# A change to a kernel

A Trainium2 kernel in raw Bass. Each change is traced through the code before it is run; then its result is given, and at the end why.

## The inputs

From the reference program:

~~~python
kernel_name = 'mk_seq_postln_d1_jaxref_r4_b9f589'
~~~

The reference program's inputs, by name, type and shape:

~~~text
L0_attn_x: float32 [4, 1024, 256]
L0_attn_W_in: float32 [1024, 256]
L0_attn_conv_w: float32 [512, 1, 4]
L0_attn_conv_b: float32 [512]
L0_attn_W_x: float32 [33, 512]
L0_attn_W_dt: float32 [512, 1]
L0_attn_b_dt: float32 [512]
L0_attn_A_log: float32 [16]
L0_attn_D: float32 [512]
L0_attn_W_out: float32 [256, 512]
L0_ffn_router_w: float32 [8, 256]
L0_ffn_expert_w1: float32 [8, 1024, 256]
L0_ffn_expert_b1: float32 [8, 1024]
L0_ffn_expert_w2: float32 [8, 256, 1024]
L0_ffn_expert_b2: float32 [8, 256]
~~~

## The kernel

This version passes the check below. Parts that the changes do not touch are left out, as marked.

~~~python
from contextlib import ExitStack
import numpy as np
import concourse.bass as bass
from concourse import mybir
ALU = mybir.AluOpType
ACT = mybir.ActivationFunctionType
AXX = mybir.AxisListType.X
F32 = mybir.dt.float32
I32 = mybir.dt.int32
U32 = mybir.dt.uint32
F32R = mybir.dt.float32r
P = 128
SEQS, SEQ, DIM = 4, 1024, 256
INNER, STATE, TAPS = 512, 16, 4
FF, EXPERTS, TOPK = 1024, 8, 2
TOKENS = SEQS * SEQ
T = 512
BLOCKS = TOKENS // T
KC = DIM // P
EC = INNER // P
TT = T // P
# ... lines 22 to 28 left out
H_RING = 5
C_RING = 3
PARTS_RING = 3
# ... lines 32 to 38 stand in the diff
def hold(eng, held):
    eng.sem_inc(held, 1)
def setup(nc, d, t):
# ... lines 42 to 62 stand in the diff
            nc.gpsimd.memset(t.before[:], 1.0).then_inc(pool_done, 1)
            nc.gpsimd.memset(t.ones[:], 1.0).then_inc(pool_done, 1)
            nc.gpsimd.memset(t.minus_half[:], -0.5).then_inc(pool_done, 1)
            nc.gpsimd.iota(t.iota_e[:], pattern=[[1, EXPERTS]], base=0, channel_multiplier=0).then_inc(pool_done, 1)
            nc.gpsimd.iota(t.token2[:].rearrange("p b j -> p (b j)"), pattern=[[TOPK * P, BLOCKS * TT]], base=0,
# ... lines 68 to 70 left out
                                    pattern=[[-1, P]], channel_multiplier=1).then_inc(pool_done, 1)
            nc.gpsimd.affine_select(out=t.before[:], in_=t.before[:], compare_op=ALU.is_gt, fill=0.0, base=0,
# ... lines 73 to 78 stand in the diff
        def _(dve):
            dve.wait_ge(pool_done, 8)
            nc.vector.tensor_copy(t.iota_ef[:], t.iota_e[:])
            nc.vector.tensor_scalar(t.base[:], t.iota_e[:], float(REGION), None, ALU.mult)
BANK_OF = {"turn0": 0, "turn1": 1, "logits": 0, "ssm": 1, "yt0": 0, "yt1": 0, "z": 1, "yt2": 0, "yt3": 0,
           "out0": 0, "ranks": 1, "out1": 1, "btok": 0, "in0": 0, "in1": 1, "ut0": 0, "ut1": 1, "ut2": 0, "ut3": 1,
           "in2": 0, "in3": 1}
BLOCK_OF = {**{u: -2 for u in ("turn0", "turn1", "logits", "ranks")},
            **{u: -1 for u in ("yt0", "yt1", "yt2", "yt3", "out0", "out1")},
            **{u: 1 for u in ("ssm", "btok", "z", "ut0", "ut1", "ut2", "ut3")},
            **{u: 2 for u in ("in0", "in1", "in2", "in3")}}
EARLY_BANK = {**{f"in{c}": 2 + c for c in range(4)}, **{f"ut{j}": 2 + j for j in range(4)}}
BANKS = 6
def bank_of(use, b):
    return EARLY_BANK[use] if b == 0 and use in EARLY_BANK else BANK_OF[use]
def bank_counts():
    fills, count = [0] * BANKS, {}
    for i in range(-2, BLOCKS + 2):
        for u in BANK_OF:
            b = i + BLOCK_OF[u]
            if 0 <= b < BLOCKS:
                fills[bank_of(u, b)] += 1
                count[u, b] = fills[bank_of(u, b)]
    return count
def mamba(nc, d, t):
    with ExitStack() as ctx:
        def sb(name, shape, dt=F32):
            return ctx.enter_context(nc.sbuf_tensor(name, shape, dt))
        def ps(name, shape):
            return ctx.enter_context(nc.psum_tensor(name, shape, F32))
        def sem(name):
            return ctx.enter_context(nc.semaphore(name))
        x_t = t.x_t
        xc = sb("xc", [P, 2, EC, T])
        dt = sb("dt", [P, 2, EC, T])
        y_u = sb("y_u", [P, EC, T])
        tmp = sb("tmp", [P, EC, T])
        u_tok = sb("u_tok", [P, TT, INNER])
        pre = sb("pre", [P, EC, T])
        ssm = sb("ssm", [2 * STATE + 1, T])
        b_tok = sb("b_tok", [P, 2, TT, STATE])
        cut = [0]
        def view(*shape):
            size = int(np.prod(shape))
            at, cut[0] = cut[0], cut[0] + size
            assert cut[0] <= t.arena.shape[1]
            names = "abcd"[:len(shape)]
            return t.arena[:, at:at + size].rearrange(
                f"p ({' '.join(names)}) -> p {' '.join(names)}", **dict(zip(names, shape)))
# ... lines 128 to 133 stand in the diff
        carry = sb("carry", [P, STATE, EC])
        halo = sb("halo", [P, EC, TAPS - 1])
# ... lines 136 to 179 left out
        assert cut[0] <= 2 * EC * T
        y_ps = ps("y_ps", [P, TT, INNER])
        d_ps = ps("d_ps", [P, 2, T])
        m_ps = ps("m_ps", [P, 2, T])
# ... lines 184 to 187 left out
        m_filled = [sem(f"m_filled{k}") for k in range(BANKS)]
        m_freed = [sem(f"m_freed{k}") for k in range(BANKS)]
        xp_done = sem("xp_done")
        tap_done = sem("tap_done")
# ... lines 192 to 197 stand in the diff
        scaled = sem("scaled")
        turned_in = sem("turned_in")
# ... lines 200 to 218 left out
        exp_done = sem("exp_done")
# ... lines 220 to 228 left out
        tails_stored = sem("tails_stored")
        raw_loaded = [sem(f"raw_loaded{k}") for k in range(PARTS_RING)]
# ... lines 231 to 244 stand in the diff
                return len(PIECE_STEPS) * i + PIECE_STEPS.index(n)
# ... lines 246 to 251 stand in the diff
        count = bank_counts()
        def bank(use, b):
            at = bank_of(use, b)
            return m_ps[:, at, :] if at < 2 else y_ps[:, at - 2, :]
        def wait_bank(eng, use, b):
            if count[use, b] > 1:
                eng.wait_ge(m_freed[bank_of(use, b)], count[use, b] - 1)
        def wait_filled(eng, use, b):
            eng.wait_ge(m_filled[bank_of(use, b)], count[use, b])
        def wait_freed(eng, use, b):
            eng.wait_ge(m_freed[bank_of(use, b)], count[use, b])
# ... lines 263 to 267 left out
        def store_tails(eng, experts):
            eng.wait_ge(tails_known, 1)
            for e in experts:
                row = eng.value_load(t.tail_at[0:1, e:e + 1], min_val=0, max_val=EXPERTS * REGION)
                eng.dma_start(d.rows[bass.ds(row, P), :], tail_row[:]).then_inc(tails_stored, 16)
        @block.sync
        def _(sp):
# ... lines 275 to 298 left out
            def step(i, scans, front, early, back, place):
                f, r, rp = i + 1, i - 1, (i - 1) % 2
                for n in range(STATE):
# ... lines 302 to 307 left out
                    if i == BLOCKS and n == 0:
                        sp.wait_ge(turned_in, EC * STEPS)
                        sp.wait_ge(scan_done, EC * STEPS)
                        hold(sp, held_sp)
                        for m in range(W_LOADS):
# ... lines 313 to 318 stand in the diff
                        for m in range(W_LOADS, W_RING * W_LOADS):
                            load_own(m)
                    if n == 4 and back:
                        if place:
                            wait_filled(sp, "logits", i - 2)
                            hold(sp, held_sp)
                        sp.dma_start(x_tok, d.x_tok[r]).then_inc(xtok_loaded, 16)
                    if n == 5 and front:
                        wait_freed(sp, "ssm", f)
                        hold(sp, held_sp)
                        sp.dma_start(d.bc[f], ssm[STATE:2 * STATE, :]).then_inc(bc_stored, 16)
                    if n == 7 and early and scans:
                        sp.wait_ge(gates_done, i + 1)
                        hold(sp, held_sp)
                        sp.dma_start(x_t[:, i % 2], d.x_t[i + 2]).then_inc(xt_loaded, 16)
                    if n == 15 and back:
# ... lines 335 to 342 stand in the diff
            for k in range(2):
                sp.wait_ge(x1_stored[k], 16 * BLOCKS // 2)
# ... lines 345 to 347 left out
        def _(pe):
            def step(i, scans, front, early, back, place):
                f, r, e, p = i + 1, i - 1, i + 2, i - 2
                def drive(n, c):
                    g = STATE * i + n
                    if c == 0:
                        pe.wait_ge(scaled, TT * (g + 1))
# ... lines 355 to 384 left out
                def in_projection(c, k):
                    if c == 0 and k == 0:
                        if e == 0:
                            pe.wait_ge(t.first_loaded, 16 * FIRST_LOADS)
                        elif e == 1:
                            pe.wait_ge(t.rest_loaded, 16 * REST_LOADS)
                        else:
                            pe.wait_ge(xt_loaded, 16 * (e - 1))
                    if k == 0:
                        wait_bank(pe, f"in{c}", e)
                    last = nc.tensor.matmul(bank(f"in{c}", e), t.w_in[:, k, c * P:(c + 1) * P], x_t[:, e % 2, k, :],
                                            start=(k == 0), stop=(k == KC - 1))
                    if k == KC - 1:
                        last.then_inc(m_filled[bank_of(f"in{c}", e)], 1)
                def ssm_projection(c):
                    if c == 0:
                        wait_bank(pe, "ssm", f)
                        pe.wait_ge(t.rest_loaded, 16 * REST_LOADS)
                        pe.wait_ge(silu_done, f + 1)
                    last = nc.tensor.matmul(bank("ssm", f)[0:2 * STATE + 1], t.w_x[:, c, :], xc[:, f % 2, c, :],
                                            start=(c == 0), stop=(c == EC - 1))
                    if c == EC - 1:
                        last.then_inc(m_filled[bank_of("ssm", f)], 1)
                def turn_b():
                    wait_bank(pe, "btok", f)
                    wait_freed(pe, "ssm", f)
                    for j in range(TT):
                        last = nc.tensor.transpose(bank("btok", f)[:, j * STATE:(j + 1) * STATE],
                                                   ssm[0:STATE, j * P:(j + 1) * P], t.ident[0:STATE, 0:STATE])
                    last.then_inc(m_filled[bank_of("btok", f)], 1)
                def spread_z():
                    wait_bank(pe, "z", f)
                    nc.tensor.matmul(bank("z", f), t.ones[2 * STATE:2 * STATE + 1, :],
                                     ssm[2 * STATE:2 * STATE + 1, :], start=True, stop=True)\
                        .then_inc(m_filled[bank_of("z", f)], 1)
                def turn_u(j):
                    use = f"ut{j}"
                    wait_bank(pe, use, f)
                    if j == 0:
                        pe.wait_ge(u_done, f + 1)
                    for c in range(EC):
                        last = nc.tensor.transpose(bank(use, f)[:, c * P:(c + 1) * P], y_u[:, c, j * P:(j + 1) * P],
                                                   t.ident[:])
                    last.then_inc(m_filled[bank_of(use, f)], 1)
                def turn_y(c):
# ... lines 430 to 436 left out
                    last.then_inc(m_filled[bank_of(use, r)], 1)
                def out_projection(half, lo, hi):
# ... lines 439 to 447 left out
                    if hi == 2 * EC:
                        last.then_inc(m_filled[bank_of(use, r)], 1)
                def turn(half):
# ... lines 451 to 458 left out
                    last.then_inc(m_filled[bank_of(use, p)], 1)
                def logits():
# ... lines 461 to 467 left out
                    last.then_inc(m_filled[bank_of("logits", p)], 1)
                def ranks():
                    wait_bank(pe, "ranks", p)
                    pe.wait_ge(member_done, p + 1)
                    flat = member[:].rearrange("p j e -> p (j e)")
                    dst = bank("ranks", p)
# ... lines 474 to 480 left out
                    last.then_inc(m_filled[bank_of("ranks", p)], 1)
                def between(n, q):
# ... lines 483 to 493 left out
                    if back:
# ... lines 495 to 499 left out
                            turn_y(2)
                        if at == (6, 1):
                            turn_y(3)
                    if front and at == (5, 0):
                        spread_z()
                    if scans:
                        gates = ((4, 2), (4, 3), (5, 1), (5, 2), (5, 3), (6, 0), (6, 2), (6, 3))
                        if at in gates:
                            gate(*divmod(gates.index(at), KC))
                        skips = ((10, 2), (12, 0), (13, 0), (13, 2))
# ... lines 510 to 514 left out
                    if place and at == (7, 2):
                        ranks()
                    if back and n in (9, 10):
                        m = 4 * (n - 9) + q
                        out_projection(1, m, m + 1)
                    if front and at == (9, 2):
                        turn_b()
# ... lines 522 to 529 stand in the diff
                        if at == (13, 3):
                            turn_u(1)
                        if at in ((14, 0), (14, 1)):
                            turn_u(2 + q)
                    if early:
                        if at in ((14, 3), (15, 0)):
                            in_projection(2, 0 if n == 14 else 1)
                        if at in ((15, 1), (15, 2)):
                            in_projection(3, q - 1)
# ... lines 539 to 553 left out
        def _(act):
            def scale(g):
                b, n = divmod(g, STATE)
                if n == 0:
                    wait_freed(act, "btok", b)
                    for j in range(TT):
                        wait_freed(act, f"ut{j}", b)
                if g >= U_RING:
                    act.wait_ge(turned_in, 4 * (g - U_RING) + 4)
# ... lines 563 to 568 stand in the diff
                    act.wait_ge(dt_done, 2 * b + 2)
                    if b == 0:
                        act.wait_ge(exp_done, 2)
                if g >= D_RING:
                    act.wait_ge(scan_done, 4 * (g - D_RING) + 4)
                nc.scalar.activation(decay[:, g % D_RING], dt[:, b % 2], ACT.Exp, scale=t.neg_a[:, n:n + 1])\
                    .then_inc(decay_done, 1)
            def high_part(k):
# ... lines 577 to 582 stand in the diff
            def step(i, scans, front, early, back, place):
                f, r, e, p = i + 1, i - 1, i + 2, i - 2
                def xp_out(c):
                    use = f"in{c}"
                    wait_filled(act, use, e)
                    if c == 0:
                        if e == 0:
                            act.wait_ge(t.taps_loaded, 16 * TAP_LOADS)
                        else:
                            act.wait_ge(dt_done, 2 * e)
                    if e % 2 == 0:
                        nc.scalar.copy(halo[:, c, :], bank(use, e)[:, T - TAPS + 1:T])
                    nc.scalar.activation(pre[:, c, :], bank(use, e), ACT.Identity,
                                         bias=t.conv_b[:, c:c + 1], scale=t.conv_w[:, c, TAPS - 1:TAPS])\
                        .then_inc(xp_done, 1)
                def silu():
                    wait_freed(act, "in2", f)
                    wait_freed(act, "in3", f)
                    if f % 2 == 1:
                        act.wait_ge(halo_chain, 6 * (f // 2) + 6)
                    if f >= 2:
                        act.wait_ge(sum_done, STATE * (f - 2) + STATE)
                    nc.scalar.activation(xc[:, f % 2], pre[:], ACT.Silu).then_inc(silu_done, 1)
# ... lines 606 to 608 left out
                def ssm_out():
                    wait_filled(act, "ssm", f)
                    if f >= 1:
                        act.wait_ge(bc_stored, 16 * f)
                    nc.scalar.copy(ssm[:], bank("ssm", f)[0:2 * STATE + 1]).then_inc(m_freed[bank_of("ssm", f)], 1)
                def yt_out(c):
                    use = f"yt{c}"
                    wait_filled(act, use, r)
                    nc.scalar.copy(tmp[:, c, :], bank(use, r)).then_inc(m_freed[bank_of(use, r)], 1)
                def btok_out():
                    wait_filled(act, "btok", f)
                    nc.scalar.copy(b_tok[:, f % 2].rearrange("p j n -> p (j n)"), bank("btok", f)[:, 0:TT * STATE])\
                        .then_inc(m_freed[bank_of("btok", f)], 1)
                def z_parts(c):
                    if c == 0:
                        wait_filled(act, "z", f)
                        act.wait_ge(silu_done, f + 1)
# ... lines 626 to 631 stand in the diff
                        last.then_inc(m_freed[bank_of("z", f)], 1)
                def soft_tail():
                    act.wait_ge(z_read, EC * (f + 1))
                    nc.scalar.activation(pre[:], pre[:], ACT.Exp, scale=-1.0).then_inc(ln_done, 1)
                    act.wait_ge(ln_done, 2 * f + 1)
                    nc.scalar.activation(pre[:], pre[:], ACT.Ln, bias=t.ones[:, 0:1]).then_inc(ln_done, 1)
                def normed():
                    act.wait_ge(rstd_done, 4 * (r + 1))
                    for j in range(TT):
                        nc.scalar.activation(xrow[:, r % 2, j, 0:DIM], xrow[:, r % 2, j, 0:DIM], ACT.Identity,
                                             bias=shift[:, j:j + 1], scale=rstd[:, j:j + 1]).then_inc(x1_done, 1)
                def ut_out(j):
                    use = f"ut{j}"
                    wait_filled(act, use, f)
                    if f >= 1:
                        act.wait_ge(scaled, TT * STATE * f)
                    nc.scalar.copy(u_tok[:, j, :], bank(use, f)).then_inc(m_freed[bank_of(use, f)], 1)
                def turned_out(half):
                    use = f"turn{half}"
                    wait_filled(act, use, p)
                    nc.scalar.copy(x1_t[:, 2 * half:2 * half + 2].rearrange("p j k q -> p (j k q)"), bank(use, p))\
                        .then_inc(m_freed[bank_of(use, p)], 1)
# ... lines 654 to 659 stand in the diff
                        y_silu()
                    if front:
                        if n == 2:
                            silu()
                        if n == 4:
                            ssm_out()
                        if n == 7:
                            soft_tail()
                        if n == 14:
                            ut_out(2)
                            ut_out(3)
# ... lines 671 to 694 left out
                    if front and n == 9:
                        btok_out()
                    if early and n in (11, 12):
                        xp_out(n - 11)
                    if front and n == 13:
                        ut_out(0)
                        ut_out(1)
                    if back and n == 14:
                        normed()
# ... lines 704 to 711 stand in the diff
        def _(dve):
            def step(i, scans, front, early, back, place):
                f, r, e, p, par, rp = i + 1, i - 1, i + 2, i - 2, i % 2, (i - 1) % 2
                def scan(n, c):
# ... lines 716 to 721 stand in the diff
                    if i % 2 == 1 and c % 2 == 0:
                        dve.wait_ge(carried, 2 * STATE * (i // 2) + 2 * n + c // 2 + 1)
                    nc.vector.tensor_tensor_scan(h[:, g % H_RING, c, :], decay[:, g % D_RING, c, :], d_ps[:, c % 2, :],
                                                 0.0 if i % 2 == 0 else carry[:, n, c:c + 1], ALU.mult, ALU.add)\
                        .then_inc(scan_done, 1)
                def tap(b, c, k):
# ... lines 728 to 732 left out
                    col = TAPS - 1 - k
                    ins = nc.vector.scalar_tensor_tensor(out=pre[:, c, k:], in0=bank(use, b)[:, 0:T - k],
# ... lines 735 to 744 stand in the diff
                    dve.wait_ge(dt_done, 2 * f + half + 1)
                    lo, hi = 2 * half, 2 * half + 2
                    last = nc.vector.tensor_tensor(y_u[:, lo:hi], dt[:, f % 2, lo:hi], xc[:, f % 2, lo:hi], ALU.mult)
                    if half == 1:
                        last.then_inc(u_done, 1)
                def residual(half):
# ... lines 751 to 757 left out
                    nc.vector.tensor_tensor(xrow[:, rp, 2 * half:2 * half + 2, 0:DIM],
                                            bank(use, r).rearrange("p (j n) -> p j n", n=DIM),
                                            x_tok[:, 2 * half:2 * half + 2, :], ALU.add)\
                        .then_inc(m_freed[bank_of(use, r)], 1)
# ... lines 762 to 772 left out
                def router_pick():
# ... lines 774 to 777 left out
                    nc.vector.tensor_copy(logit[:].rearrange("p j e -> p (j e)"),
                                          bank("logits", p)[:, 0:TT * EXPERTS])\
                        .then_inc(m_freed[bank_of("logits", p)], 1)
# ... lines 781 to 801 left out
                def router_sum():
                    dve.wait_ge(ex_done, p + 1)
                    nc.vector.tensor_reduce(total[:], ex[:], AXX, ALU.add).then_inc(summed, 1)
# ... lines 805 to 807 left out
                def router_rank():
                    wait_filled(dve, "ranks", p)
                    counts = bank("ranks", p)
                    nc.vector.tensor_tensor(
                        rank[:], counts[:, 0:TT * EXPERTS].rearrange("p (j e) -> p j e", e=EXPERTS),
                        t.base[:].unsqueeze(1).broadcast_to([P, TT, EXPERTS]), ALU.add).then_inc(ranked, 1)
                    dve.wait_ge(ranked, p + 1)
                    nc.vector.tensor_tensor(t.base[:], t.base[:], counts[:, TT * EXPERTS:(TT + 1) * EXPERTS],
                                            ALU.add).then_inc(m_freed[bank_of("ranks", p)], 1)
                def router_place():
                    dve.wait_ge(spread, p + 1)
                    nc.vector.tensor_reduce(rk[:], onehot[:], AXX, ALU.add).then_inc(pos_done, 1)
# ... lines 820 to 822 left out
                def own_low(m):
                    dve.wait_ge(w_high, m + 1)
                    nc.vector.tensor_tensor(own_weights(m, 1).bitcast(F32R), own_weights(m, 1), own_weights(m, 0),
                                            ALU.subtract).then_inc(w_low, 1)
                def diagonals():
# ... lines 828 to 835 stand in the diff
                        if scans:
                            scan(n, q)
# ... lines 838 to 844 left out
                        if front:
                            if n == 0 and q < 3:
                                tap(f, 2, q + 1)
                            if at in ((0, 3), (1, 0), (1, 1)):
# ... lines 849 to 856 stand in the diff
                            if at == (3, 0):
                                router_pick()
# ... lines 859 to 866 left out
                        if early:
# ... lines 868 to 876 left out
            def tables():
# ... lines 878 to 884 left out
                dve.wait_ge(w_low, W_RING * W_LOADS)
# ... lines 886 to 922 left out
        def _(pool):
            def times_c(g, half):
                b, n = divmod(g, STATE)
                pool.wait_ge(scan_done, 4 * g + 2 * half + 2)
                lo, hi = 2 * half, 2 * half + 2
                if b % 2 == 0:
                    nc.gpsimd.tensor_copy(carry[:, n, lo:hi].unsqueeze(2), h[:, g % H_RING, lo:hi, T - 1:T])\
# ... lines 930 to 933 left out
                nc.gpsimd.tensor_tensor(h[:, g % H_RING, lo:hi, :], h[:, g % H_RING, lo:hi, :],
                                        c_row[:, g % C_RING:g % C_RING + 1, :].broadcast_to([P, 2, T]), ALU.mult)\
                    .then_inc(hc_done, 1)
            def low_part(k):
                pool.wait_ge(high_done, k + 1)
# ... lines 939 to 944 stand in the diff
                    pool.wait_ge(weighed, b + 1)
                    pool.wait_ge(x1_done, TT * (b + 1))
                    hold(pool, held_pool)
                for c in range(TOPK):
                    pool.indirect_dma_start(
                        out=d.rows, out_offset=bass.IndirectOffsetOnAxis(ap=pos[:, b % 2, j, c:c + 1], axis=0),
                        in_=xrow[:, b % 2, j, :], in_offset=None).then_inc(rows_sent[b % 2], 16)
            def step(i, scans, front, early, back, place):
                f, r, e, p, rp = i + 1, i - 1, i + 2, i - 2, (i - 1) % 2
                def halo_sums():
                    pool.wait_ge(xp_done, EC * e)
                    links = 6 * (e // 2)
                    def taps(k):
                        return halo[:, :, TAPS - 1 - k:], t.conv_w[:, :, TAPS - 1 - k:TAPS - k]
                    src, w = taps(3)
                    nc.gpsimd.tensor_tensor(halo_sum[:], src, w.broadcast_to([P, EC, 3]), ALU.mult)\
                        .then_inc(halo_chain, 1)
                    for k in (2, 1):
                        src, w = taps(k)
# ... lines 964 to 967 left out
                        nc.gpsimd.tensor_tensor(halo_sum[:, :, 0:k], halo_sum[:, :, 0:k], halo_term[:, :, 0:k],
                                                ALU.add).then_inc(halo_chain, 1)
# ... lines 970 to 975 left out
                def rstds():
                    pool.wait_ge(norm_chain, r + 1)
                    nc.gpsimd.tensor_scalar(var[:, TT:], mv[:, :, 0], -1.0, None, ALU.mult).then_inc(rstd_done, 1)
                    nc.gpsimd.tensor_scalar(var[:, 0:TT], mv[:, :, 1], EPS, None, ALU.add).then_inc(rstd_done, 1)
# ... lines 980 to 982 left out
                    nc.gpsimd.tensor_tensor(shift[:], var[:, TT:], rstd[:], ALU.mult).then_inc(rstd_done, 1)
# ... lines 984 to 987 left out
                def router_shift():
                    nc.gpsimd.tensor_tensor(ex[:], top[:], top[:, :, 0:1].broadcast_to([P, TT, EXPERTS]),
                                            ALU.subtract).then_inc(shifted, 1)
                def router_den():
                    pool.wait_ge(summed, 4 * p + 1)
                    nc.gpsimd.tensor_scalar(den[:], total[:], 1e-9, None, ALU.mult).then_inc(summed, 1)
                    for k in range(TOPK):
                        pool.wait_ge(summed, 4 * p + 2 + k)
                        nc.gpsimd.tensor_tensor(den[:], den[:], ex[:, :, k], ALU.add).then_inc(summed, 1)
# ... lines 997 to 1001 left out
                def router_spread():
                    pool.wait_ge(ranked, p + 1)
                    nc.gpsimd.tensor_tensor(onehot[:], onehot[:], rank[:].unsqueeze(2)
                                            .broadcast_to([P, TT, TOPK, EXPERTS]), ALU.mult).then_inc(spread, 1)
                def sent():
                    pool.wait_ge(rows_sent[rp], 16 * TT * TOPK * ((i - 3) // 2 + 1))
                    pool.sem_inc(xrow_free, 1)
# ... lines 1009 to 1013 left out
                for n in range(STATE):
# ... lines 1015 to 1037 left out
                    if back and r >= 2 and n == 5:
                        sent()
# ... lines 1040 to 1045 stand in the diff
def experts(nc, d, t):
    with ExitStack() as ctx:
        def sb(name, shape, dt=F32):
            return ctx.enter_context(nc.sbuf_tensor(name, shape, dt))
        def ps(name, shape):
            return ctx.enter_context(nc.psum_tensor(name, shape, F32))
        def sem(name):
            return ctx.enter_context(nc.semaphore(name))
        b1 = sb("b1", [P, EXPERTS, FF])
        b2 = sb("b2", [P, EXPERTS, DIM])
        FC = FF // P
# ... lines 1057 to 1088 left out
        held_sp, held_pool = sem("held_sp2"), sem("held_pool2")
# ... lines 1090 to 1095 left out
        def _(sp):
            def load_expert(e):
# ... lines 1098 to 1100 left out
                for m in range(loads):
                    lo, hi = m * PIECES // W_LOADS, (m + 1) * PIECES // W_LOADS
                    sp.wait_ge(w_loaded[e], 16 * (m + 2))
                    sp.dma_start(t.w[:, e % W_RING, lo:hi].rearrange("p q h n -> p q (h n)"),
                                 d.parts[e, lo:hi].rearrange("q p h n -> p q (h n)")).then_inc(w_loaded[e], 16)
                sp.wait_ge(w_loaded[e], 16 * (loads + 2))
                sp.sem_inc(w_ready, 1)
# ... lines 1108 to 1121 left out
        def _(pool):
            pool.sem_inc(y_free, Y_RING)
            def load_x(s, k):
# ... lines 1125 to 1129 left out
                pool.dma_start(xg[:, k], d.rows[bass.ds(row, P), :]).then_inc(x_loaded[k], 16)
            for s in range(X_RING):
                load_x(s, s)
            def send(s, k):
                if not isinstance(s, int) or s >= Y_RING:
                    pool.wait_ge(y_sent[k], (16 // Y_RING) * (s - k))
                    pool.sem_inc(y_free, 1)
# ... lines 1137 to 1154 left out
        def _(act):
            def read_xt(s, k):
# ... lines 1157 to 1159 left out
                nc.scalar.copy(xg_t[:, k, 0].rearrange("p k q -> p (k q)"), xt_ps[:, 0:KC * P]).then_inc(x_high, 1)
            def gelu(s):
                for g in range(2):
# ... lines 1163 to 1165 left out
                    lo, hi = g * FC // 2, (g + 1) * FC // 2
                    nc.scalar.activation(h_t[:, lo:hi, :], ht_ps[:, lo:hi, :], ACT.Gelu).then_inc(gelu_done, 1)
                    act.wait_ge(gelu_done, 2 * s + g + 1)
                    nc.scalar.copy(h_parts[:, 0, lo:hi, :], h_t[:, lo:hi, :]).then_inc(h_high, 1)
# ... lines 1170 to 1183 left out
        def _(pe):
# ... lines 1185 to 1240 left out
            pe.sem_inc(y_ps_done, 1)
# ... lines 1242 to 1257 left out
        def _(dve):
            def tag(s, x):
# ... lines 1260 to 1274 left out
                nc.vector.scalar_tensor_tensor(out=tags[:, k, 3:4], in0=xg[:, x, DIM + 2:DIM + 3],
                                               scalar=tags[:, k, 1:2], in1=tags[:, k, 2:3], op0=ALU.mult,
                                               op1=ALU.add).then_inc(tag_chain, 1)
            def expert_of(s):
                return dve.value_load(t.slot_ei[0:1, bass.ds(s, 1)], min_val=0, max_val=EXPERTS - 1)
            def bias_h(s, e):
                for g in range(2):
# ... lines 1282 to 1284 left out
                    nc.vector.tensor_tensor(h[:, g * HALF:(g + 1) * HALF], h_ps[:, g, :],
                                            b1[:, bass.ds(e, 1), g * HALF:(g + 1) * HALF].squeeze(1),
                                            ALU.add).then_inc(h_done, 1)
# ... lines 1288 to 1292 left out
            def h_rest(s):
                for g in range(2):
                    dve.wait_ge(h_high, 2 * s + g + 1)
                    lo, hi = g * FC // 2, (g + 1) * FC // 2
                    nc.vector.tensor_tensor(h_parts[:, 1, lo:hi, :], h_t[:, lo:hi, :],
                                            h_parts[:, 0, lo:hi, :].bitcast(F32), ALU.subtract).then_inc(h_low, 1)
# ... lines 1299 to 1328 left out
def combine(nc, d, t):
    with ExitStack() as ctx:
# ... lines 1331 to 1338 left out
        rstd = ctx.enter_context(nc.sbuf_tensor("c_rstd", [P, B, 2, G], F32))
        sem = lambda name: ctx.enter_context(nc.semaphore(name))
# ... lines 1341 to 1356 left out
        def _(pool):
            def add(m):
# ... lines 1359 to 1400 left out
        def _(act):
            for m in range(N):
                b = m % B
                act.wait_ge(rstd_done, 2 * m + 2)
                for g in range(G):
                    nc.scalar.activation(o[:, b, g, :], o[:, b, g, :], ACT.Identity, bias=rstd[:, b, 1, g:g + 1],
                                         scale=rstd[:, b, 0, g:g + 1]).then_inc(o_done, 1)
# ... lines 1408 to 1413 left out
def build(nc, d):
    assert EXPERTS == BLOCKS and PIECES == STATE and PW == DIM
    d.bc = nc.dram_tensor("c_rows", [BLOCKS, STATE, T], F32, kind="Internal").ap()
    d.parts = nc.dram_tensor("weight_parts", [EXPERTS, PIECES, P, 2, PW], F32, kind="Internal").ap()
# ... lines 1418 to 1421 left out
    with ExitStack() as ctx:
        def sb(name, shape, dt=F32):
            return ctx.enter_context(nc.sbuf_tensor(name, shape, dt))
        t.ident = sb("ident", [P, P])
        t.before = sb("before", [P, P])
        t.ones = sb("ones", [P, P])
# ... lines 1428 to 1441 left out
        with ExitStack() as phase:
            def sb(name, shape, dt=F32):
                return phase.enter_context(nc.sbuf_tensor(name, shape, dt))
            t.w_in = sb("w_in", [P, KC, 2 * INNER])
# ... lines 1446 to 1448 left out
            t.w_dt = sb("w_dt", [P, EC])
            t.b_dt = sb("b_dt", [P, EC])
            t.neg_a = sb("neg_a", [P, STATE])
            t.d_col = sb("d_col", [P, EC])
# ... lines 1453 to 1455 left out
            t.x_t = sb("x_t", [P, 2, KC, T])
            t.first_loaded = phase.enter_context(nc.semaphore("first_loaded"))
            t.taps_loaded = phase.enter_context(nc.semaphore("taps_loaded"))
            t.rest_loaded = phase.enter_context(nc.semaphore("rest_loaded"))
# ... lines 1460 to 1464 left out
def kernel(L0_attn_x, L0_attn_W_in, L0_attn_conv_w, L0_attn_conv_b, L0_attn_W_x, L0_attn_W_dt, L0_attn_b_dt,
# ... lines 1466 to 1498 left out
    d.x_t = nc.dram_tensor("in_x_t", arrays["in_x_t"].shape, F32, kind="ExternalInput").ap()
    d.x_tok = nc.dram_tensor("in_x_tok", arrays["in_x_tok"].shape, F32, kind="ExternalInput").ap()
    d.w_in = nc.dram_tensor("in_w_in", arrays["in_w_in"].shape, F32, kind="ExternalInput").ap()
# ... lines 1502 to 1504 left out
    d.w_dt = nc.dram_tensor("in_w_dt", arrays["in_w_dt"].shape, F32, kind="ExternalInput").ap()
    d.b_dt = nc.dram_tensor("in_b_dt", arrays["in_b_dt"].shape, F32, kind="ExternalInput").ap()
    d.a_log = nc.dram_tensor("in_a_log", arrays["in_a_log"].shape, F32, kind="ExternalInput").ap()
    d.d_skip = nc.dram_tensor("in_d_skip", arrays["in_d_skip"].shape, F32, kind="ExternalInput").ap()
    d.w_out = nc.dram_tensor("in_w_out", arrays["in_w_out"].shape, F32, kind="ExternalInput").ap()
    d.router = nc.dram_tensor("in_router", arrays["in_router"].shape, F32, kind="ExternalInput").ap()
    d.pieces = nc.dram_tensor("in_pieces", arrays["in_pieces"].shape, F32, kind="ExternalInput").ap()
# ... lines 1512 to 1517 left out
~~~

## The check

Each version is built for the chip and then run in the instruction-level simulator with its race detector on. The run must end, and the outputs must be finite and agree with the reference within bounds. A version can fail by a data race, a semaphore race, a deadlock, NaN or inf, wrong values, a read of memory that it has not written, or a refusal by the build. The simulator fills memory that was never written with NaN and refuses most reads of bytes that still belong to an earlier tile.

## Change 1, to the kernel above

~~~diff
--- before.py
+++ after.py
@@ -32,7 +32,7 @@
 LEAD = 2
 PIECES, PW = 16, 256
 W_LOADS = 4
-FIRST_LOADS, TAP_LOADS, REST_LOADS = 2, 2, 8
+FIRST_LOADS, TAP_LOADS, REST_LOADS = 2, 2, 9
 W_RING = 3
 Y_RING = 4
 X_RING = 4
@@ -42,21 +42,23 @@
     with ExitStack() as ctx:
         pool_done = ctx.enter_context(nc.semaphore("setup_pool"))
         block = ctx.enter_context(nc.Block())
-        first = [(t.w_in, d.w_in.rearrange("(k p) n -> p k n", p=P)), (t.x_t[:, 0], d.x_t[0])]
+        w_in = d.w_in.rearrange("(k p) n -> p k n", p=P)
+        first = [(t.w_in[:, :, 0:INNER], w_in[:, :, 0:INNER])]
+        early = [(t.x_t[:, 0], d.x_t[0])]
         taps = [(t.conv_w, d.conv_w), (t.conv_b, d.conv_b)]
         rest = [(t.w_x, d.w_x.rearrange("(c p) n -> p c n", p=P)),
                 (t.w_dt, d.w_dt), (t.b_dt, d.b_dt),
                 (t.neg_a, d.a_log.partition_broadcast(P)),
-                (t.d_col, d.d_skip), (t.x_t[:, 1], d.x_t[1]),
+                (t.w_in[:, :, INNER:2 * INNER], w_in[:, :, INNER:2 * INNER]), (t.d_col, d.d_skip), (t.x_t[:, 1], d.x_t[1]),
                 (t.w_out, d.w_out.rearrange("(c p) n -> p c n", p=P)),
                 (t.router, d.router.rearrange("(k p) n -> p k n", p=P))]
-        assert (len(first), len(taps), len(rest)) == (FIRST_LOADS, TAP_LOADS, REST_LOADS)
+        assert (len(first) + len(early), len(taps), len(rest)) == (FIRST_LOADS, TAP_LOADS, REST_LOADS)
         @block.sync
         def _(sp):
             for dst, src in first:
-                sp.dma_start(dst[:], src).then_inc(t.first_loaded, 16)
+                sp.dma_start(dst, src).then_inc(t.first_loaded, 16)
             for dst, src in rest:
-                sp.dma_start(dst[:], src).then_inc(t.rest_loaded, 16)
+                sp.dma_start(dst if isinstance(dst, bass.AP) else dst[:], src).then_inc(t.rest_loaded, 16)
         @block.gpsimd
         def _(pool):
             nc.gpsimd.memset(t.ident[:], 0.0).then_inc(pool_done, 1)
@@ -73,6 +75,8 @@
                                     pattern=[[1, P]], channel_multiplier=-1).then_inc(pool_done, 1)
         @block.scalar
         def _(act):
+            for dst, src in early:
+                act.dma_start(dst, src).then_inc(t.first_loaded, 16)
             for dst, src in taps:
                 act.dma_start(dst[:], src).then_inc(t.taps_loaded, 16)
         @block.vector
@@ -128,6 +132,7 @@
         ub = view(U_RING, TT, INNER)
         decay = view(D_RING, EC, T)
         h = view(H_RING, EC, T)
+        assert EC * T == PIECES // 4 * 2 * PW and H_RING >= 4
         assert U_RING * TT * INNER + EC * T == PIECES * 2 * PW
         c_row = view(C_RING, T)
         parts = view(PARTS_RING, 2, PW)
@@ -192,6 +197,7 @@
         halo_chain = sem("halo_chain")
         silu_done = sem("silu_done")
         z_read = sem("z_read")
+        sizes_read = sem("sizes_read")
         ln_done = sem("ln_done")
         dt_done = sem("dt_done")
         u_done = sem("u_done")
@@ -231,14 +237,18 @@
         raw_w_loaded = [sem(f"raw_w_loaded{m}") for m in range(W_RING * W_LOADS)]
         w_high = sem("w_high")
         w_low = sem("w_low")
+        first_raw = [sem(f"first_raw{m}") for m in range(4)]
+        first_high = sem("first_high")
+        first_low = sem("first_low")
+        first_stored = sem("first_stored")
         high_done = sem("high_done")
         low_done = sem("low_done")
         parts_stored = [sem(f"parts_stored{k}") for k in range(PARTS_RING)]
         held_sp, held_act, held_dve, held_pool = sem("held_sp"), sem("held_act"), sem("held_dve"), sem("held_pool")
         block = ctx.enter_context(nc.Block())
         STEPS = STATE * BLOCKS
-        PIECE_STEPS = (0, 1, 3, 4, 6, 8, 9, 10, 11, 12)
-        PARTED = (EXPERTS - W_RING) * PIECES
+        PIECE_STEPS = (0, 1, 3, 4, 6, 8, 10, 12)
+        PARTED = (EXPERTS - W_RING - 1) * PIECES
         assert len(PIECE_STEPS) * BLOCKS == PARTED
         def piece_of(i, n):
             if n in PIECE_STEPS and 0 <= i < BLOCKS:
@@ -246,6 +256,10 @@
             return None
         def raw_piece(k):
             return d.pieces[W_RING + k // PIECES, k % PIECES]
+        FIRST_PARTS = 4
+        FIRST_PIECES = PIECES // FIRST_PARTS
+        first_parts = h[:, 0:FIRST_PARTS].rearrange("p s c n -> p s (c n)")\
+            .rearrange("p s (q h n) -> p s q h n", h=2, n=PW)
         def own_weights(m, h):
             e, q = divmod(m, W_LOADS)
             return t.w[:, e, q * PIECES // W_LOADS:(q + 1) * PIECES // W_LOADS, h, :]
@@ -313,6 +327,7 @@
                             load_own(m)
                     if i == BLOCKS and n == 2:
                         sp.wait_ge(sum_done, STEPS)
+                        sp.wait_ge(first_stored, 16 * FIRST_PARTS)
                         for slot in range(PARTS_RING):
                             sp.wait_ge(parts_stored[slot], 16 * len(range(slot, PARTED, PARTS_RING)))
                         hold(sp, held_sp)
@@ -335,8 +350,17 @@
                         sp.wait_ge(x1_done, TT * (r + 1))
                         hold(sp, held_sp)
                         sp.dma_start(d.x1[r], xrow[:, rp, :, 0:DIM]).then_inc(x1_stored[rp], 16)
+            last = EXPERTS - 1
+            for m in range(FIRST_PARTS):
+                sp.dma_start(first_parts[:, m, :, 1], d.pieces[last, m * FIRST_PIECES:(m + 1) * FIRST_PIECES]
+                             .rearrange("q p n -> p q n")).then_inc(first_raw[m], 16)
             for k in range(PARTS_RING):
                 sp.dma_start(parts[:, k, 1], raw_piece(k)).then_inc(raw_loaded[k], 16)
+            for m in range(FIRST_PARTS):
+                sp.wait_ge(first_low, m + 1)
+                hold(sp, held_sp)
+                sp.dma_start(d.parts[last, m * FIRST_PIECES:(m + 1) * FIRST_PIECES]
+                             .rearrange("q p h n -> p q h n"), first_parts[:, m]).then_inc(first_stored, 16)
             iterations(sp, step)
             store_tails(sp, range(0, EXPERTS // 2))
             sp.dma_start(d.rows[EXPERTS * REGION:EXPERTS * REGION + P, :], tail_row[:]).then_inc(tails_stored, 16)
@@ -522,8 +546,8 @@
                     if early:
                         if at in ((10, 1), (10, 3)):
                             in_projection(0, q // 3)
-                        if at in ((11, 1), (11, 2)):
-                            in_projection(1, q - 1)
+                        if at in ((11, 3), (12, 0)):
+                            in_projection(1, 0 if n == 11 else 1)
                     if front:
                         if at == (12, 3):
                             turn_u(0)
@@ -563,6 +587,10 @@
                 for j in range(TT):
                     nc.scalar.activation(ub[:, g % U_RING, j, :], u_tok[:, j, :], ACT.Identity,
                                          scale=b_tok[:, b % 2, j, n:n + 1]).then_inc(scaled, 1)
+            def first_scale(j):
+                wait_filled(act, f"ut{j}", 0)
+                nc.scalar.activation(ub[:, 0, j, :], bank(f"ut{j}", 0), ACT.Identity,
+                                     scale=b_tok[:, 0, j, 0:1]).then_inc(scaled, 1)
             def decays(g):
                 b, n = divmod(g, STATE)
                 if n == 0:
@@ -577,6 +605,9 @@
                 act.wait_ge(raw_loaded[k % PARTS_RING], 16 * (k // PARTS_RING) + 16)
                 nc.scalar.copy(parts[:, k % PARTS_RING, 0].bitcast(F32R), parts[:, k % PARTS_RING, 1])\
                     .then_inc(high_done, 1)
+            def first_part(m):
+                act.wait_ge(first_raw[m], 16)
+                nc.scalar.copy(first_parts[:, m, :, 0].bitcast(F32R), first_parts[:, m, :, 1]).then_inc(first_high, 1)
             def own_high(m):
                 act.wait_ge(raw_w_loaded[m], 16)
                 nc.scalar.copy(own_weights(m, 0).bitcast(F32R), own_weights(m, 1)).then_inc(w_high, 1)
@@ -626,6 +657,8 @@
                         act.wait_ge(t.rest_loaded, 16 * REST_LOADS)
                     nc.scalar.activation(pre[:, c, :], bank("z", f), ACT.Abs,
                                          bias=t.b_dt[:, c:c + 1], scale=t.w_dt[:, c:c + 1]).then_inc(z_read, 1)
+                    if f == 0:
+                        return
                     last = nc.scalar.activation(dt[:, f % 2, c, :], bank("z", f), ACT.Relu,
                                                 bias=t.b_dt[:, c:c + 1], scale=t.w_dt[:, c:c + 1])
                     if c == EC - 1:
@@ -654,6 +687,36 @@
                 def router_exp():
                     act.wait_ge(shifted, p + 1)
                     nc.scalar.activation(ex[:], ex[:], ACT.Exp).then_inc(ex_done, 1)
+                if i == -2:
+                    first_part(0)
+                    for c in range(EC):
+                        xp_out(c)
+                    first_part(1)
+                    first_part(2)
+                    return
+                if i == -1:
+                    silu()
+                    act.wait_ge(t.rest_loaded, 16 * REST_LOADS)
+                    first_part(3)
+                    ssm_out()
+                    for c in range(EC):
+                        z_parts(c)
+                    soft_tail()
+                    btok_out()
+                    nc.scalar.activation(t.neg_a[:], t.neg_a[:], ACT.Exp).then_inc(exp_done, 1)
+                    decays(0)
+                    xp_out(0)
+                    xp_out(1)
+                    wait_freed(act, "btok", 0)
+                    for j in range(TT):
+                        first_scale(j)
+                    for j in range(TT):
+                        ut_out(j)
+                    scale(1)
+                    decays(1)
+                    xp_out(2)
+                    xp_out(3)
+                    return
                 for n in range(STATE):
                     g = STATE * i + n
                     if back and n == 2:
@@ -704,8 +767,6 @@
                     if early and n == 15:
                         xp_out(2)
                         xp_out(3)
-            act.wait_ge(t.rest_loaded, 16 * REST_LOADS)
-            nc.scalar.activation(t.neg_a[:], t.neg_a[:], ACT.Exp).then_inc(exp_done, 1)
             iterations(act, step)
             store_tails(act, range(EXPERTS // 2, EXPERTS))
         @block.vector
@@ -716,6 +777,8 @@
                     g = STATE * i + n
                     dve.wait_ge(turned_in, 4 * g + c + 1)
                     if c == 0:
+                        if g == 0:
+                            dve.wait_ge(first_stored, 16 * FIRST_PARTS)
                         dve.wait_ge(decay_done, g + 1)
                         if g >= H_RING:
                             dve.wait_ge(sum_done, g - H_RING + 1)
@@ -735,10 +798,23 @@
                                                          scalar=t.conv_w[:, c, col:col + 1], in1=pre[:, c, k:],
                                                          op0=ALU.mult, op1=ALU.add)
                     ins.then_inc(tap_done if k < TAPS - 1 else m_freed[bank_of(use, b)], 1)
+                def first_sizes():
+                    wait_filled(dve, "z", f)
+                    dve.wait_ge(t.rest_loaded, 16 * REST_LOADS)
+                    for c in range(EC):
+                        nc.vector.tensor_scalar(dt[:, f % 2, c, :], bank("z", f), t.w_dt[:, c:c + 1],
+                                                t.b_dt[:, c:c + 1], ALU.mult, ALU.add).then_inc(sizes_read, 1)
+                    dve.wait_ge(z_read, EC * (f + 1))
+                    dve.wait_ge(sizes_read, EC)
+                    dve.sem_inc(m_freed[bank_of("z", f)], 1)
                 def add_sizes(half):
                     if half == 0:
                         dve.wait_ge(ln_done, 2 * f + 2)
                     lo, hi = 2 * half, 2 * half + 2
+                    if f == 0:
+                        nc.vector.scalar_tensor_tensor(out=dt[:, f % 2, lo:hi], in0=dt[:, f % 2, lo:hi], scalar=0.0,
+                                                       in1=pre[:, lo:hi], op0=ALU.max, op1=ALU.add).then_inc(dt_done, 1)
+                        return
                     nc.vector.tensor_tensor(dt[:, f % 2, lo:hi], dt[:, f % 2, lo:hi], pre[:, lo:hi], ALU.add)\
                         .then_inc(dt_done, 1)
                 def inputs(half):
@@ -828,8 +904,6 @@
                     dve.wait_ge(t.rest_loaded, 16 * REST_LOADS)
                     for c in range(EC):
                         nc.vector.tensor_scalar(t.diag_d[:, c, :], t.ident[:], t.d_col[:, c:c + 1], None, ALU.mult)
-                    dve.wait_ge(exp_done, 1)
-                    nc.vector.tensor_scalar(t.neg_a[:], t.neg_a[:], -1.0, None, ALU.mult).then_inc(exp_done, 1)
                 for n in range(STATE):
                     for q in range(4):
                         at = (n, q)
@@ -849,8 +923,14 @@
                                 tap(f, 3, 4 * n + q - 2)
                             if f == 0 and at == (5, 0):
                                 diagonals()
+                            if f == 0 and at == (5, 1):
+                                first_sizes()
                             if at in ((9, 2), (9, 3)):
                                 add_sizes(q - 2)
+                            if f == 0 and at == (10, 0):
+                                dve.wait_ge(exp_done, 1)
+                                nc.vector.tensor_scalar(t.neg_a[:], t.neg_a[:], -1.0, None, ALU.mult)\
+                                    .then_inc(exp_done, 1)
                             if at in ((10, 1), (10, 3)):
                                 inputs(q // 2)
                         if place:
@@ -939,6 +1019,10 @@
                 slot = k % PARTS_RING
                 nc.gpsimd.tensor_tensor(parts[:, slot, 1].bitcast(F32R), parts[:, slot, 1], parts[:, slot, 0],
                                         ALU.subtract).then_inc(low_done, 1)
+            def first_rest(m):
+                pool.wait_ge(first_high, m + 1)
+                nc.gpsimd.tensor_tensor(first_parts[:, m, :, 1].bitcast(F32R), first_parts[:, m, :, 1],
+                                        first_parts[:, m, :, 0], ALU.subtract).then_inc(first_low, 1)
             def send_rows(b, j):
                 if j == 0:
                     pool.wait_ge(pos_done, 2 * b + 2)
@@ -1040,6 +1124,8 @@
                     if back and n == 12:
                         rstds()
             pool.sem_inc(xrow_free, 2)
+            for m in range(FIRST_PARTS):
+                first_rest(m)
             iterations(pool, step)
             for k in range(2):
                 pool.wait_ge(rows_sent[k], 16 * TT * TOPK * BLOCKS // 2)
~~~

### Trace

1. The diff, hunk by hunk.
- Constants: REST_LOADS goes from 8 to 9.
- `setup`: w_in is loaded in halves, x_t[:, 0] moves to the ACT queue, and `dst` may be an AP.
- `mamba` declarations: an assertion on h, plus semaphores sizes_read, first_raw[4], first_high, first_low and first_stored. PIECE_STEPS shrinks to 8 entries and PARTED to 64. `first_parts` is a view over h slots 0..3.
- SP: loads and stores of expert 7 through `first_parts`, and a wait on first_stored at the end.
- PE: in_projection(1) moves to (11,3) and (12,0).
- ACT: first_scale, first_part, an early return in z_parts, and written-out orders for i = -2 and i = -1. The Exp of neg_a moves.
- DVE: a wait on first_stored at g = 0, first_sizes (PSUM bank of z, dt), another add_sizes for f = 0, and the negation of neg_a moves to (10,0).
- Pool: first_rest four times before the iterations.

2. Load counts. `first` has 1 entry and `early` has 1, which matches FIRST_LOADS 2. `rest` holds w_x, w_dt, b_dt, a_log, w_in upper half, d_skip, x_t[1], w_out and router, 9 in all. Both loads of first_loaded add 16, and PE waits for 32, the full total, so neither load can stand in for the other. in_projection reads columns c*P below INNER, which is the half in `first`. The upper half is needed by the gates in scanning steps, and ssm_projection has already waited for 16 * REST_LOADS on PE. These counts agree.

3. Pieces. PARTED = (8 - 3 - 1) * 16 = 64, and 8 steps * 8 blocks = 64. raw_piece covers experts 3 to 6, and SP handles expert 7. The view is 4 slots of 4 * 512 = 2048 floats, equal to 4 pieces * 2 * 256. The assertion EC * T == 4 * 2 * 256 holds. The tiling is complete.

4. Is h free when scanning begins? Each store into d.parts[7] adds 16 to first_stored. DVE at g = 0 does `dve.wait_ge(first_stored, 16 * FIRST_PARTS)`, which is 64, the full total. Pool touches h only after scan_done. The chain within a part is DMA, first_raw[m] 16, ACT, first_high m+1, Pool, first_low m+1, SP. Every link is waited on. The final `sp.wait_ge(first_stored, ...)` covers the DRAM side.

5. Can SP's wait for first_low before `iterations` block progress? first_part(3) sits on ACT after silu() of block 0. That needs taps on DVE, in-projections on PE and the setup loads, none of which comes from SP's iterations. SP then reaches its bc store. No cycle appears there.

6. Waits at i = -1 (f = 0, e = 1). Bank 1 fills are ssm(0) #1, z(0) #2, in1(1) #3 and in3(1) #4. Bank 0 fills are btok(0) #1, in0(1) #2 and in2(1) #3. ACT runs ssm_out, and PE spreads z at (5,0). DVE at (5,1) waits for z, and for z_read 4 from ACT's Abs. ACT's soft_tail gives ln_done 2, and DVE's add_sizes gives dt_done 2. PE's turn_b at (9,2) feeds btok_out. ACT's Exp gives exp_done 1, and DVE at (10,0) gives 2, on which decays(0) waits. xp_out(0) needs in0(1) from (10,1)/(10,3), and xp_out(1) needs in1(1), which needs m_freed[1] at 2: ssm by ACT, z by DVE's `sem_inc`. turn_u(0) at (12,3) needs u_done from (10,3). The order can be carried through; left-out DVE lines hold the early taps.

7. Does the new z path order its two PSUM readers? ACT: `wait_filled(act, "z", f)`, then Abs over bank("z", 0), which is m_ps[:, 1]. DVE: `wait_filled(dve, "z", f)`, then four tensor_scalar over the same bank. Both wait for the same m_filled[1] value 2. DVE's wait on z_read comes only after its four reads, and ACT waits for nothing from sizes_read. Formerly ACT alone made both passes over z. Now ACT and DVE read one bank on all four quadrants with nothing between them. The Trainium skill's page "PSUM — Partial Sum Buffer" says that such a pair raises a collision, reads against reads included. This is a bank conflict on the printed lines.

8. Is the dt data itself ordered? first_sizes waits for `sizes_read` 4 before its sem_inc, so add_sizes later reads landed dt. It reads pre after ln_done 2. The max with 0 then add gives relu + log term, matching the other branch. The negation of neg_a waits for exp_done 1. Values are right here.

9. First scaling. first_scale(j) waits for ut{j}(0) filled and reads bank 2 + j; b_tok is covered by `wait_freed(act, "btok", 0)`. It writes ub slot 0 and adds 4 to scaled. Then ut_out(0..3) copies banks 2..5 into u_tok, each copy incrementing its bank's m_freed on completion. PE cannot refill the banks before that, and both reads are by ACT.

10. What does scale(1) wait for next? Its body is printed: for n == 0 it waits for btok freed and for every ut{j} freed; for g >= U_RING it waits for turned_in. From the assertion, U_RING * 2048 + 2048 = 8192, so U_RING = 3. With g = 1, n = 1, neither branch is taken. It issues `nc.scalar.activation(ub[:, 1, j, :], u_tok[:, j, :], ...)` for j = 0..3 immediately after the four copies that wrote u_tok.

11. Does any other wait close it? ut_out's wait_filled was already satisfied in first_scale and says nothing of ACT's copies. The ut_out `scaled` wait applies only for f >= 1. Formerly scale(0) held `wait_freed(act, f"ut{j}", b)`, waits by ACT on its own copies' completion; first_scale replaced scale(0) and these went with it. The Trainium skill's VectorE page reports stale same-engine reads without a semaphore, names a ScalarE accumulator case too, and says that the compiler treats same-engine read-after-write as needing one. The kernel follows that elsewhere: soft_tail waits for ln_done between its Exp and Ln. So the u_tok copy and read are unordered, on every schedule.

12. Remaining places. The move of in_projection(1) keeps bank 1's order: out1 earlier at n = 9, 10, in1, then ut1 at (13,3). xp_out(0) at e = 1 waits for dt_done 2 before overwriting pre. decays(1) reads neg_a and dt after decays(0)'s waits. No further fault appears.

13. Weighing. No deadlock or wrong formula stands out. Two faults of one class remain: ACT and DVE reading z's bank together, and, more certain, scale(1) reading u_tok with no wait on ACT's own copies. The forecast is that the race detector stops the run, most probably at u_tok in the step i = -1.

Verdict before the run: it fails with a data race (chance of passing: 10 in 100).

### Result

The version failed with a data race.

~~~text
PsumBankConflict: PSUM bank conflict (core 0): DVE READ(m_ps) and the earlier Activation READ(m_ps) both use PSUM bank 7, partitions 0-31, and nothing orders them: the earlier instruction is Activation instruction #18 and engine DVE is only synchronized with Activation instructions through #17.
Prior Instruction I-7481 : ACT Activation wait:S[rest_loaded]>=144 out=[dt.float32@pre_set:[[2048, 128], [1, 512]]] in=[dt.float32@m_ps_set+512:[[1024, 128], [1, 512]], dt.float32@b_dt_set:[[4, 128], [1, 1]], dt.float32@w_dt_set:[[4, 128], [1, 1]], 0] func=ActivationFunctionType.Abs  update:S[z_read]++1
Current Instruction I-9180 : DVE TensorScalarPtr wait:S[rest_loaded]>=144 out=[dt.float32@dt_set:[[4096, 128], [1, 512]]] in=[dt.float32@m_ps_set+512:[[1024, 128], [1, 512]], dt.float32@w_dt_set:[[4, 128], [1, 1]], dt.float32@b_dt_set:[[4, 128], [1, 1]]] op0=AluOpType.mult reverse0=False op1=AluOpType.add reverse1=False apply_transpose=False is_tensor_scalar_addr=False is_scalar_tensor_tensor=False is_tensor_tensor_scan=False negate_second_output=False  update:S[sizes_read]++1
~~~

## Trying a fix

Step 7 found this fault: I-7481 is ACT's `Abs` updating `z_read`, I-9180 is `first_sizes` updating `sizes_read`, both on PSUM bank 7, `m_ps_set+512`. The `z_read` wait must precede DVE's reads. The repair also restores the copy waits for `scale(1)` missed in steps 10 and 11.

~~~diff
--- before.py
+++ after.py
@@ -713,4 +713,6 @@
                     for j in range(TT):
                         ut_out(j)
+                    for j in range(TT):
+                        wait_freed(act, f"ut{j}", 0)
                     scale(1)
                     decays(1)
@@ -801,9 +803,9 @@
                 def first_sizes():
                     wait_filled(dve, "z", f)
+                    dve.wait_ge(z_read, EC * (f + 1))
                     dve.wait_ge(t.rest_loaded, 16 * REST_LOADS)
                     for c in range(EC):
                         nc.vector.tensor_scalar(dt[:, f % 2, c, :], bank("z", f), t.w_dt[:, c:c + 1],
                                                 t.b_dt[:, c:c + 1], ALU.mult, ALU.add).then_inc(sizes_read, 1)
-                    dve.wait_ge(z_read, EC * (f + 1))
                     dve.wait_ge(sizes_read, EC)
                     dve.sem_inc(m_freed[bank_of("z", f)], 1)
~~~

All four `Abs` reads complete before DVE reads the bank, and ACT's path to them needs nothing from `first_sizes`, so no cycle arises. Banks 2 to 5 each reach `m_freed` 2 when `ut_out` finishes, so the new waits end and order `u_tok`. No count or space changes. The remaining risk is a fault in the rewritten ACT order at i = -1 or on a left-out line that the first stop hid. Chance of passing: 80 in 100.

The patched version passed the check.

The pass confirms that with both hunks in place the check finds no race and no deadlock; the patched version was not run on a chip. Moving the `z_read` wait cures the bank conflict and gives up the overlap of ACT's and DVE's reads of z, which one bank cannot allow on the same quadrants. The `wait_freed` loop before `scale(1)` answers steps 10 and 11, but no run tested it alone, so its need is not proven by this pass.

## Why change 1 failed

The deciding rule comes from the message, and the Trainium skill's PSUM page agrees: two engines on one bank and quadrant at the same time collide, reads against reads included. Before the change ACT alone made both passes over z, Abs then Relu, and freed the bank afterwards. A run on a chip would go wrong when the reads overlap, and both wait for the same fill: the page measured error 1004 and wrong data for colliding readers.

The trace in hindsight. The forecast of a data race was right. Step 7 decided it, naming the two engines, the bank and the late `z_read` wait.

Step 4 is false where it says "Pool touches h only after scan_done". `first_rest` reads and writes `first_parts`, a view of `h`, gated by `first_high`; DVE's wait for `first_stored` 64 still protects the scan.

Step 13 is wrong in "most probably at u_tok": the run stopped at z's bank.

The u_tok fault of steps 10 and 11 was never reported by a run. The patched version does not have it, since `wait_freed(act, f"ut{j}", 0)` now stands before `scale(1)`. Step 6 rested partly on left-out DVE lines for the early taps, as it said.

To carry over. When one of two passes over a PSUM tile moves to another engine, check that something orders the two engines' accesses to that bank wherever they share a quadrant, even if both only read; a shared fill semaphore orders each with the producer, not with each other.
